# A change to a kernel

A Trainium2 kernel in raw Bass. Each change is traced through the code before it is run; then its result is given, and at the end why.

## The inputs

From the reference program:

~~~python
kernel_name = 'mk_xattn_ffn_d2_seqx_r8_87b434'
~~~

The reference program's inputs, by name, type and shape:

~~~text
x: float32 [32, 64, 512]
ctx_4096: float32 [32, 64, 512]
L0_xattn_Wq: float32 [512, 4096]
L0_xattn_bq: float32 [4096]
L0_xattn_Wkv: float32 [512, 2048]
L0_xattn_bkv: float32 [2048]
L0_xattn_Wo: float32 [4096, 512]
L0_xattn_bo: float32 [512]
L0_ffn_gate_w: float32 [512, 8]
L0_ffn_up_w: float32 [512, 1024]
L0_ffn_down_w: float32 [1024, 512]
L0_ffn_fc1_w: float32 [512, 256]
L0_ffn_fc2_w: float32 [256, 512]
L0_ffn_expert_w: float32 [256, 256]
L0_ffn_ln_gamma: float32 [512]
L0_ffn_ln_beta: float32 [512]
L1_xattn_wq: float32 [512, 512]
L1_xattn_wk: float32 [128, 512]
L1_xattn_wv: float32 [128, 512]
L1_xattn_wo: float32 [512, 512]
L1_xattn_ln_w: float32 [512]
L1_ffn_W_gate: float32 [512, 8]
L1_ffn_b_gate: float32 [8]
L1_ffn_W_e: float32 [8, 512, 512]
L1_ffn_b_e: float32 [8, 512]
~~~

## The kernel

This version passes the check below. Parts that the changes do not touch are left out, as marked.

~~~python
from collections import namedtuple
from contextlib import ExitStack
import concourse.bass as bass
from concourse import mybir
F32 = mybir.dt.float32
F16 = mybir.dt.float16
U32 = mybir.dt.uint32
ACT = mybir.ActivationFunctionType
ALU = mybir.AluOpType
AX = mybir.AxisListType
ds = bass.ds
P = 128
# ... lines 13 to 16 left out
NC = 4
# ... lines 18 to 40 left out
Place = namedtuple("Place", "qs PT ks qT kT V E PP on onh oT yn b_q b_kv b_tq b_tk b_s b_tp b_pv b_to b_y")
WQ, UP0, UP1, SMALL, DN0, DN1, FC2KV, WO = range(8)
PIECES = (WQ, UP0, UP1, SMALL, DN0, DN1, FC2KV, WO, 8, 9, 12, 13, 10, 11, 14, 15)
def build(nc, x, ctxT, wB, wX, biasB, bo, gam, bet, lnw, be, bg, w_split, out):
    with ExitStack() as stack:
# ... lines 46 to 49 left out
        banks = [stack.enter_context(nc.psum_tensor(f"bank{i}", [P, 512], F32))[:, :] for i in range(8)]
# ... lines 51 to 125 left out
            return cols.rearrange("p (g n) -> p g n", g=NG)
        def vhalves(cols):
            return cols.rearrange("p (b s n) -> p b s n", b=2, s=2)
        def ohalves(cols):
            return cols.bitcast(F16).rearrange("p (b s n) -> p b s n", b=2, s=2)
        def oturned(cols):
            return cols.bitcast(F16).rearrange("p (s u n) -> p s u n", s=4, u=2)
        def exps(cols):
            return cols.rearrange("p (k m) -> p k m", m=64)
        def phalves(cols):
            return cols.rearrange("p (k s m) -> p k s m", s=2, m=64)
        tmp = R2[:, 18432:20480].bitcast(F32).rearrange("p (i n) -> p i n", i=2)
        acc = R2[:, 20480:21504].bitcast(F32)
        REST = Place(qs=heads(R4[:, 4096:6144]), PT=R4[:, 4096:6144], ks=kheads(R4[:, 6144:7168]), qT=qturned(R4[:, 7168:9216]),
                     kT=kturned(R4[:, 9216:10240]), V=vhalves(R4[:, 10240:10752]), E=exps(R4[:, 10752:12800].bitcast(F32)),
                     PP=phalves(R2[:, 16384:18432]), on=R4[:, 12800:13312].bitcast(F32), onh=ohalves(R5[:, 0:512]),
                     oT=oturned(R5[:, 512:1024]), yn=yn, b_q=0, b_kv=1, b_tq=(4, 5), b_tk=6, b_s=(0, 1),
                     b_tp=((4, 5), (4, 5)), b_pv=6, b_to=7, b_y=7)
        V_odd = vhalves(R4[:, 11776:12288])
        LATER = REST._replace(qs=heads(CT0[:, 0:2048]))
        TILE1 = REST._replace(qT=qturned(R3[:, 3072:4096].bitcast(F16)), kT=kturned(R3[:, 1024:1536].bitcast(F16)),
                              PP=phalves(R3[:, 2048:3072].bitcast(F16)), onh=ohalves(R2[:, 16384:17408].bitcast(F32)),
                              oT=oturned(R2[:, 17408:18432].bitcast(F32)), yn=R3[:, 2560:3072], b_tq=(5, 0), b_tk=1)
        yn2 = R3[:, 1536:2048]
        y_last = R2[:, 15360:16384].bitcast(F32)
        T20 = parts(R1, 0, KC, P)
        TILE0 = Place(qs=heads(R1[:, 1024:3072]), PT=R1[:, 1024:3072], ks=kheads(R1[:, 3072:4096]), qT=qturned(R1[:, 4096:6144]),
                      kT=kturned(R1[:, 6144:7168]), V=vhalves(R1[:, 7168:7680]), E=exps(R3[:, 0:1024]),
                      PP=phalves(R3[:, 1024:2048].bitcast(F16)), on=R1[:, 7680:8192].bitcast(F32),
                      onh=ohalves(R3[:, 2048:2560]), oT=oturned(R3[:, 0:512]), yn=R1[:, 7168:8192].bitcast(F32),
# ... lines 156 to 161 stand in the diff
            if early(n):
                return [home(n).E[:, 8 * h:8 * h + 8, :] for h in range(2)]
            return [banks[i].rearrange("p (k m) -> p k m", m=64) for i in s_banks(n, b)]
        def home(n):
            if isinstance(n, int) and n < 3:
                return (TILE0, TILE1, REST)[n]
            return LATER
        def v_home(n, odd):
            return V_odd if odd and not early(n) else home(n).V
        raw_in = [sem("raw_in0"), sem("raw_in1")]
        x_in = [sem(f"x_in{c}") for c in range(NC)]
        const_in, out_done = sem("const_in"), sem("out_done")
        be_in = {e: sem(f"be_in{e}") for e in range(0, NE, 2)}
        w_scaled, w_hi, w_lo = sem("w_scaled"), sem("w_hi"), sem("w_lo")
        w0_hi, w0_lo = sem("w0_hi"), sem("w0_lo")
        kv0_in, q0_in, o0_in, ctx0_in, bias_in = (sem(n) for n in ("kv0_in", "q0_in", "o0_in", "ctx0_in", "bias_in"))
        ctx_hi, ctx_lo = sem("ctx_hi"), sem("ctx_lo")
        id_zero, id_ready, bias_ready, bo_added = sem("id_zero"), sem("id_ready"), sem("bias_ready"), sem("bo_added")
        n_bn, n_mv, n_arg, n_ln, n_r0, n_a, n_a2, n_b, n_r = (sem("n_" + s) for s in "bn mv arg ln r0 a a2 b r".split())
        fx_in = [sem(f"fx_in{t}") for t in range(TC)]
        n_xn, n_hi, n_lo, n_turned, n_stored = (sem("n_" + s) for s in "xn hi lo turned stored".split())
        p_mm, p_hi, p_lo = sem("p_mm"), sem("p_hi"), sem("p_lo")
        s_mm, s_max, s_sub, s_exp, s_sum, s_rec, s_prob, s_phi, s_plo = (
            sem("s_" + s) for s in "mm max sub exp sum rec prob phi plo".split())
        t_in = [sem("t_in0"), sem("t_in1")]
        o_mm, o_hi, o_lo = sem("o_mm"), sem("o_hi"), sem("o_lo")
        y_mm, y_add = sem("y_mm"), sem("y_add")
        u_mm, u_rel, u_sq, u_hi, u_lo = (sem("u_" + s) for s in "mm rel sq hi lo".split())
        g_mm, g_top, g_sum = sem("g_mm"), sem("g_top"), sem("g_sum")
        f_mm, f_rt, f_y, f_t, f_g, f_b, f_add = (sem("f_" + s) for s in "mm rt y t g b add".split())
        y_bn, y_mv, y_arg, y_ln, y_r0, y_a, y_a2, y_b, y_r = (sem("y_" + s) for s in "bn mv arg ln r0 a a2 b r".split())
        a_q, a_qhi, a_qlo, a_kv, a_kvhi, a_klo, a_kdup = (sem("a_" + s) for s in "q qhi qlo kv kvhi klo kdup".split())
        fn_in, an_in = sem("fn_in"), sem("an_in")
        q_in, k_in, pr_in = [sem("q_in0"), sem("q_in1")], sem("k_in"), sem("pr_in")
        a_tq, a_tqev, a_tk, a_tkev = (sem("a_" + s) for s in "tq tqev tk tkev".split())
        b_s, b_max, b_sub, b_exp, b_sum, b_rec, b_phi, b_plo = (
            sem("b_" + s) for s in "s max sub exp sum rec phi plo".split())
        b_t, b_tev, b_o, b_on, b_ohi, b_olo = (sem("b_" + s) for s in "t tev o on ohi olo".split())
        a_to, a_toev, a_y, a_add = (sem("a_" + s) for s in "to toev y add".split())
        r_mm, r_lg, r_top, r_idx, r_f, r_m1, r_m2, r_mask = (sem("r_" + s) for s in "mm lg top idx f m1 m2 mask".split())
# ... lines 202 to 209 left out
        def alone(eng, sem_, value):
            eng.wait_ge(sem_, value)
            eng.sem_inc(waits_passed, 1)
# ... lines 213 to 234 left out
        def _(sp):
# ... lines 236 to 301 left out
            def expert(e):
                ready(8 + e, 0, 2048, R1 if e < 4 else R2, 4096 * (e % 4), 2048, we_in[e])
# ... lines 304 to 349 left out
            def turn_q(n):
                sp.wait_ge(a_qlo, n + 1)
                sp.wait_ge(b_s, n * 2)
                for b in range(2):
                    sp.dma_start_transpose(REST.qT[:, b], home(n).qs[64 * b:64 * b + 64].rearrange("p h s d -> p (h s d)")).then_inc(q_in[b], 16)
# ... lines 355 to 397 left out
        def _(pool):
# ... lines 399 to 405 left out
            def split(conv, src, hi, lo, scale=WS, row_scale=None):
                if row_scale is None:
                    g.tensor_scalar(src, src, scale, 1.0, ALU.mult, ALU.mult).then_inc(w_scaled, 1)
                else:
                    for k in range(KC):
                        last = g.tensor_scalar(src[:, k * D:(k + 1) * D], src[:, k * D:(k + 1) * D],
                                               row_scale[:, k:k + 1], scale, ALU.mult, ALU.mult)
                    last.then_inc(w_scaled, 1)
                alone(pool, w_scaled, conv + 1)
                g.tensor_scalar(hi, src, 1.0, 1.0, ALU.mult, ALU.mult).then_inc(w_hi, 1)
                pool.wait_ge(w_hi, conv + 1)
                rest(src, hi, lo)
            def rest(src, hi, lo):
                for a in range(0, src.shape[1], FINE):
                    q = slice(a, a + FINE)
                    last = g.tensor_tensor(lo[:, q], src[:, q], hi[:, q], ALU.subtract)
# ... lines 422 to 426 left out
            def group_piece(k, slot, arrivals, par, j, src=None):
                alone(pool, raw_in[slot], arrivals * 16)
# ... lines 429 to 439 left out
            g.tensor_scalar(biases, biases, WS, 1.0, ALU.mult, ALU.mult).then_inc(bias_ready, 1)
# ... lines 441 to 443 left out
            for counted in (w_scaled, w_hi, w_lo):
                pool.sem_inc(counted, 7)
            def spare_piece(conv, slot, arrivals, stored, row_scale=None):
                alone(pool, raw_in[slot], arrivals * 16)
                src, hi, lo = raw[:, slot, :], staged[:, 0:2048], staged[:, 2048:4096]
                if row_scale is None:
                    g.tensor_scalar(src, src, WS, 1.0, ALU.mult, ALU.mult).then_inc(w_scaled, 1)
                else:
                    for k in range(KC):
                        last = g.tensor_scalar(src[:, k * D:(k + 1) * D], src[:, k * D:(k + 1) * D],
                                               row_scale[:, k:k + 1], WS, ALU.mult, ALU.mult)
                    last.then_inc(w_scaled, 1)
                if stored is not None:
                    alone(pool, st_out, stored * 16)
                alone(pool, w_scaled, conv + 1)
                g.tensor_scalar(hi, src, 1.0, 1.0, ALU.mult, ALU.mult).then_inc(w_hi, 1)
# ... lines 460 to 482 left out
                spare_piece(conv, conv % 2, conv // 2 - 1, NX - 3 + m)
            pool.wait_ge(y_mm, 8 * 16)
            g.memset(TILE0.ks[:, :, :, 3, :], 0.0).then_inc(z0_ready, 1)
            g.memset(TILE0.qs[:, :, 3, :], 0.0).then_inc(z0_ready, 1)
            pool.wait_ge(n_lo, attn_stat(0) + 1)
            pool.wait_ge(z0_ready, 2)
            g.memset(TILE0.V[64:P, :, 1, :], 0.0).then_inc(z0_ready, 1)
            pool.wait_ge(u_mm, 12 * NC)
            pool.wait_ge(g_mm, NC)
            pool.wait_ge(u_sq, 8 * NC)
            g.memset(REST.ks[:, :, :, 3, :], 0.0).then_inc(z_ready, 1)
            g.memset(REST.qs[:, :, 3, :], 0.0).then_inc(z_ready, 1)
            pool.wait_ge(z_ready, 3)
            g.memset(REST.V[64:P, :, 1, :], 0.0).then_inc(z_ready, 1)
            pool.wait_ge(z_ready, 4)
            pool.wait_ge(b_plo, 4)
            g.memset(V_odd[64:P, :, 1, :], 0.0).then_inc(z_ready, 1)
            pool.wait_ge(z_ready, 5)
            def add_experts(n):
                for e in range(1, NE):
                    pool.wait_ge(e_rel, n * NE + e + 1)
                    if e > 1:
                        pool.wait_ge(e_acc, n * (NE - 1) + e - 1)
                    g.tensor_tensor(acc, acc, tmp[:, e % 2, :], ALU.add).then_inc(e_acc, 1)
                pool.wait_ge(e_acc, n * (NE - 1) + NE - 1)
                xt = X[:, ds(n, 1), :].rearrange("p a d -> p (a d)")
                g.tensor_tensor(xt, xt, acc, ALU.add).then_inc(x_done, 1)
            add_experts(0)
            with pool.Fori(1, NT) as n:
                add_experts(n)
# ... lines 513 to 525 stand in the diff
            nc.scalar.activation(s[:, k:2 * k], s[:, 0:k], ACT.Ln).then_inc(sem_ln, 1)
            act.wait_ge(sem_ln, n + 1)
            nc.scalar.activation(s[:, 2 * k:3 * k], s[:, k:2 * k], ACT.Exp, scale=-0.5).then_inc(sem_r0, 1)
        cbn = cstat[:, 0:24].rearrange("p (t k) -> p t k", t=TC)
        cmv = cstat[:, 24:32].rearrange("p (t k) -> p t k", t=TC)
        croot = cstat[:, 32:56]
        def chunk_stats(dve, c, tile):
            for t in range(TC):
                nc.vector.bn_stats(cbn[:, t, :], tile(t)).then_inc(n_bn, 1)
            chunk_var(dve, c)
        def chunk_var(dve, c, first=None):
            first = c * TC if first is None else first
            for t in range(TC):
                alone(dve, n_bn, first + (t + 1))
                nc.vector.bn_aggr(cmv[:, t, :], cbn[:, t, :]).then_inc(n_mv, 1)
            dve.wait_ge(n_mv, first + TC)
            nc.vector.tensor_scalar(croot[:, 0:TC], cmv[:, :, 1], EPS, None, ALU.add).then_inc(n_arg, 1)
        def chunk_root(act, c):
            root(act, croot, TC, c, n_arg, n_ln, n_r0)
        def chunk_newton(dve, c):
            newton(dve, croot, TC, c, n_r0, n_a, n_a2, n_b, n_r)
        def chunk_xn(dve, n, t, xt, buf):
            if t >= 2:
                dve.wait_ge(n_lo, n - 1)
            nc.vector.tensor_scalar(buf[:, t % 2, :], xt, cmv[:, t, 0:1], croot[:, 5 * TC + t:5 * TC + t + 1],
                                    ALU.subtract, ALU.mult).then_inc(n_xn, 1)
        def tile_lo(dve, n, par, src, turned=None):
            dve.wait_ge(n_hi, n + 1)
            w(dve, n_turned, n - 1 if turned is None else turned)
            nc.vector.tensor_tensor(room(par)[:, 1, :], src, room(par)[:, 0, :], ALU.subtract).then_inc(n_lo, 1)
        def tile_hi(act, n, par, src, turned=None):
            act.wait_ge(n_xn, n + 1)
            w(act, n_turned, n - 1 if turned is None else turned)
            nc.scalar.activation(room(par)[:, 0, :], src, ACT.Copy).then_inc(n_hi, 1)
# ... lines 560 to 566 left out
        def tile_store(act, n, bank, dst):
            act.wait_ge(n_turned, n + 1)
            nc.scalar.activation(dst, banks16[bank][:, 0:2 * KC * P].rearrange("p (a n) -> p a n", a=2 * KC),
                                 ACT.Copy).then_inc(n_stored, 1)
        def norm_stats(dve, n, par, xt, rms=False):
            s = stat[:, 16 * par:16 * par + 16]
            nc.vector.bn_stats(s[:, 0:6], xt).then_inc(n_bn, 1)
            alone(dve, n_bn, n + 1)
            nc.vector.bn_aggr(s[:, 6:8], s[:, 0:6]).then_inc(n_mv, 1)
            dve.wait_ge(n_mv, n + 1)
            nc.vector.tensor_scalar(s[:, 8:9], s[:, 7:8], 1.0 + EPS if rms else 1.0, EPS * EPS if rms else EPS,
                                    ALU.mult, ALU.add).then_inc(n_arg, 1)
        def norm_root(act, n, par):
            root(act, stat[:, 16 * par + 8:16 * par + 14], 1, tile_root(n), n_arg, n_ln, n_r0)
        def norm_apply(dve, n, par, xt, buf):
            s = stat[:, 16 * par:16 * par + 16]
            newton(dve, s[:, 8:14], 1, tile_root(n), n_r0, n_a, n_a2, n_b, n_r)
            nc.vector.tensor_scalar(buf, xt, s[:, 6:7], s[:, 13:14], ALU.subtract, ALU.mult).then_inc(n_xn, 1)
# ... lines 585 to 591 left out
        def _(pe):
# ... lines 593 to 629 left out
            def b_pv(s, jb):
# ... lines 631 to 635 left out
                elif not (isinstance(s, int) and s == 0):
# ... lines 637 to 674 left out
            def b_step(s, c, par, last, norm=None, split=None):
# ... lines 676 to 681 left out
                early = isinstance(s, int) and s < 2
# ... lines 683 to 685 left out
                if last:
                    for t in range(TC):
                        out(t)
                    b_pv(s, 0)
                    b_pv(s, 1)
                    turn(0)
                    turn(1)
                    b_pv(s, 2)
                    b_pv(s, 3)
# ... lines 695 to 714 left out
                b_pv(s, 0)
                b_pv(s, 1)
                proj(4)
                b_pv(s, 2)
                b_pv(s, 3)
                proj(5)
                if early:
# ... lines 722 to 790 left out
            def project(n, ctx_t, tt):
                pl = home(n)
# ... lines 793 to 797 left out
                group3(banks[pl.b_q], [(lambda p, k=k: tt[:, p, k, :], lambda p, k=k: Wq1[:, p, k, :]) for k in range(KC)], a_q)
                group3(banks[pl.b_kv][:, 0:256], [(lambda p, k=k: ctx_t(p, k), lambda p, k=k: Wkv1[:, p, k, :])
                                                  for k in range(KC)], a_kv)
            def turn_q(n):
                pe.wait_ge(a_qlo, n + 1)
                pl = home(n)
                for t in range(16):
                    bank, k = pl.b_tq[t // 8], t % 8
                    last = pe.transpose(banks16[bank][:, k * P:(k + 1) * P],
                                        pl.qs[:, 2 * t:2 * t + 2].rearrange("p h s d -> p (h s d)"), ident)
                last.then_inc(a_tq, 1)
            def turn_k(n):
                pe.wait_ge(a_kdup, n + 1)
                for g in range(NG):
                    last = pe.transpose(banks16[home(n).b_tk][:, g * P:(g + 1) * P], home(n).ks[:, g].rearrange("p j s d -> p (j s d)"), ident)
                last.then_inc(a_tk, 1)
            def scores(n, b):
# ... lines 815 to 819 left out
                    if n < 2:
                        pe.wait_ge(a_tqev, n + 1)
                        pe.wait_ge(a_tkev, n + 1)
                    else:
                        pe.wait_ge(k_in, (n - 1) * 16)
                elif n < 2:
                    pe.wait_ge(b_sub, n * 2 + 1)
                else:
                    pe.wait_ge(b_plo, n * 2)
                    pe.wait_ge(b_tev, 4)
                if n >= 2:
                    pe.wait_ge(q_in[b], (n - 1) * 16)
                pl = home(n)
                for blk in range(16):
                    j, g = blk % 2, blk // 2
                    rows = slice(64 * j, 64 * j + 48)
                    last = pe.matmul(banks[s_banks(n, b)[j]][:, g * 64:(g + 1) * 64],
                                     pl.qT[rows, b, 2 * g:2 * g + 2, :].rearrange("p t l -> p (t l)"),
                                     pl.kT[rows, g, b * 64:(b + 1) * 64], start=True, stop=True)
                last.then_inc(b_s, 1)
            def turn_p(n, b):
                pe.wait_ge(b_plo, n * 2 + b + 1)
                if b == 1:
                    pe.wait_ge(b_tev, n * 2 + 1)
                for blk in range(16):
                    last = pe.transpose(banks16[home(n).b_tp[b][blk // 8]][:, (blk % 8) * P:(blk % 8 + 1) * P],
                                        home(n).PP[:, blk].rearrange("p s m -> p (s m)"), ident)
                last.then_inc(b_t, 1)
            def weigh_v(n, b):
                if n < 2:
# ... lines 850 to 856 stand in the diff
                    g = blk % NG
                    for p in range(2):
                        last = pe.matmul(banks[pl.b_pv][:, blk * 16:(blk + 1) * 16], pl.PT[:, blk * P:(blk + 1) * P],
                                         v_home(n, n % 2)[:, b, p, g * 16:(g + 1) * 16], start=(p == 0), stop=(p == 1))
                last.then_inc(b_o, 1)
            def turn_o(n):
                pe.wait_ge(b_olo, n * 2 + 2)
                for b in range(2):
                    for p in range(2):
                        for q in range(2):
                            k = b * 4 + p * 2 + q
                            last = pe.transpose(banks16[home(n).b_to][:, k * P:(k + 1) * P], home(n).onh[:, b, p, q * P:(q + 1) * P], ident)
                last.then_inc(a_to, 1)
            def output(n):
                pe.wait_ge(a_toev, n + 1)
                group3(banks[home(n).b_y], [(lambda p, qu=qu: home(n).oT[:, 2 * p + qu // 2, qu % 2, :], lambda p, qu=qu: Wo1[:, p, qu, :])
                                  for qu in range(4)], a_y)
            def gate(n, tt):
                if n < 1:
                    pe.wait_ge(n_stored, ffn_turn(n) + 1)
                else:
                    pe.wait_ge(fn_in, n * 16)
                pe.wait_ge(a_add, n + 1)
                group3(banks[7][:, 0:NE], [(lambda p, k=k: tt[:, p, k, :], lambda p, k=k: Wg1[:, p, k, :])
                                           for k in range(KC)], r_mm)
            def expert(n, e, tt):
                if isinstance(n, int) and n == 0:
                    pe.wait_ge(we_in[e], 16)
                    pe.wait_ge(f_y, NT)
                if not (isinstance(n, int) and n == 0 and e < 2):
                    pe.wait_ge(e_bias, n * NE + e - 1)
                group3(banks[2 + e % 2], [(lambda p, k=k: tt[:, p, k, :], lambda p, k=k: We[e][:, p, k, :])
                                          for k in range(KC)], e_mm)
# ... lines 890 to 993 left out
        def _(act):
            sc = nc.scalar
# ... lines 996 to 998 left out
            def w0_part(dst, src):
                sc.activation(dst, src, ACT.Copy, scale=WS).then_inc(w0_hi, 1)
# ... lines 1001 to 1003 left out
            sc.activation(CT[:, 0, 0].rearrange("p k n -> p (k n)"), raw[:, 1, :], ACT.Copy).then_inc(ctx_hi, 1)
# ... lines 1005 to 1007 left out
            def proj_hi(s, g, j, place=None):
                alone(act, p_mm, s * 6 + (j if place is None else place) + 1)
                if j < 4:
                    sc.activation(qT[:, 0, :, j, :], banks[j % 2].rearrange("p (b l) -> p b l", l=64), ACT.Identity, bias=bias_col(g * HG, j)).then_inc(p_hi, 1)
                elif j == 4:
                    sc.activation(kT[:, 0, :], banks[0], ACT.Identity, bias=bias_col(g, 32)).then_inc(p_hi, 1)
                else:
                    v = banks[1].rearrange("p (t d) -> p t d", t=TC)
                    for odd in range(2):
                        for half in range(2):
                            last = sc.activation(V[64 * half:64 * half + 64, odd:BC:2, 0, :],
                                                 v[64 * odd:64 * odd + 64], ACT.Copy, scale=UN)
                    last.then_inc(p_hi, 1)
            def o_part(s, g, jb):
                alone(act, o_mm, s * 4 + jb + 1)
                sc.activation(oT[:, 0, :, jb * P:(jb + 1) * P], banks[6 + jb % 2].rearrange("p (h n) -> p h n", h=HG), ACT.Identity,
                              bias=bias_col(g, 40)).then_inc(o_hi, 1)
            def b_step(s, g, gn, last, norm=None):
# ... lines 1026 to 1031 left out
                def turned_x(t):
                    if norm is not None and norm < NT:
                        x_turned(norm + t, t)
                    elif norm is not None:
                        tile_store(act, norm + t, 2 + t % 2, T1[:, :, :, t * P:(t + 1) * P].rearrange("p s k n -> p (s k) n"))
                def exp(hf):
                    act.wait_ge(s_sub, s * 2 + hf + 1)
                    e = Eb[:, 8 * hf:8 * hf + 8, :]
                    sc.activation(e, e, ACT.Exp, scale=SC0).then_inc(s_exp, 1)
                def phi(hf):
                    act.wait_ge(s_prob, s * 2 + hf + 1)
                    w(act, t_in[hf], s * 16)
                    sc.activation(PPb[:, 8 * hf:8 * hf + 8, 0, :], Eb[:, 8 * hf:8 * hf + 8, :], ACT.Copy).then_inc(s_phi, 1)
# ... lines 1045 to 1070 left out
                early = isinstance(s, int) and s < NC - 1
                exp(0)
                exp(1)
                if early:
# ... lines 1075 to 1077 left out
                if early:
# ... lines 1079 to 1082 left out
                    sc.activation(CT[:, s + 1, 0].rearrange("p k n -> p (k n)"), raw[:, s % 2, :], ACT.Copy).then_inc(ctx_hi, 1)
# ... lines 1084 to 1148 left out
            def job(c, q):
                kind, m = JOBS[q]
                act.wait_ge(u_mm, c * 12 + q + 1)
                if kind == UP:
                    sc.activation(rel[:, m % 2, :], banks[q % 2], ACT.Relu, scale=UN).then_inc(u_rel, 1)
                    act.wait_ge(u_sq, c * 8 + m + 1)
                    sc.activation(hT[:, 0, m, :], h32, ACT.Copy).then_inc(u_hi, 1)
                else:
                    dst = (xlT if kind == FC1 else eoT)[:, 0, m, :]
                    sc.activation(dst, banks[q % 2], ACT.Copy, scale=UN).then_inc(u_hi, 1)
# ... lines 1159 to 1192 left out
            def expert(n, e):
                act.wait_ge(e_bias, n * NE + e + 1)
                if e == 0:
                    act.wait_ge(r_mask, n + 1)
                    w(act, x_done, n)
                dst = acc if e == 0 else tmp[:, e % 2, :]
                sc.activation(dst, tmp[:, e % 2, :], ACT.Relu, scale=msk[:, 16 + e:17 + e]).then_inc(e_rel, 1)
            def project_hi(n):
                pl = home(n)
# ... lines 1202 to 1204 left out
                q = banks[pl.b_q].rearrange("p (h d) -> p h d", h=32)
                sc.activation(pl.qs[:, :, 0, :], q, ACT.Copy)
                sc.activation(pl.qs[:, :, 2, :], q, ACT.Copy).then_inc(a_qhi, 1)
                act.wait_ge(a_kv, n + 1)
                k = banks[pl.b_kv][:, 0:P].rearrange("p (g d) -> p g d", g=NG)
                sc.activation(pl.ks[:, :, 0, 0, :], k, ACT.Copy)
                sc.activation(pl.ks[:, :, 0, 1, :], k, ACT.Copy)
                for b in range(2):
                    for half in range(2):
                        last = sc.activation(v_home(n, n % 2)[64 * half:64 * half + 64, b, 0, :],
                                             banks[pl.b_kv][64 * b:64 * b + 64, P:2 * P], ACT.Copy, scale=UN)
                last.then_inc(a_kvhi, 1)
            def turned_q(n):
                pl = home(n)
                act.wait_ge(a_tq, n + 1)
                for h in range(2):
                    last = sc.activation(pl.qT[:, :, 8 * h:8 * h + 8, :].rearrange("p b t l -> p t b l"),
                                         banks16[pl.b_tq[h]].rearrange("p (t b l) -> p t b l", t=8, b=2), ACT.Copy)
                last.then_inc(a_tqev, 1)
            def turned_k(n):
                act.wait_ge(a_tk, n + 1)
                sc.activation(home(n).kT, banks16[home(n).b_tk].rearrange("p (t n) -> p t n", t=8), ACT.Copy).then_inc(a_tkev, 1)
            def exponentials(n, b):
                m = n * 2 + b + 1
                act.wait_ge(b_sub, m)
                for S in s_parts(n, b):
                    last = sc.activation(S, S, ACT.Exp, scale=SC1)
                last.then_inc(b_exp, 1)
                act.wait_ge(b_exp, m)
                if n >= 2:
                    w(act, pr_in, (m - 5) * 16)
                for h, S in enumerate(s_parts(n, b)):
                    last = sc.activation(home(n).PP[:, 8 * h:8 * h + 8, 0, :], S, ACT.Copy, scale=PS)
                last.then_inc(b_phi, 1)
            def turned_p(n, b):
                act.wait_ge(b_t, n * 2 + b + 1)
                if b == 1:
                    act.wait_ge(b_o, n * 2 + 1)
                for h in range(2):
                    last = sc.activation(home(n).PT[:, h * 1024:(h + 1) * 1024], banks16[home(n).b_tp[b][h]], ACT.Copy)
# ... lines 1245 to 1251 stand in the diff
                    last = sc.activation(home(n).oT[:, :, :, b * 64:(b + 1) * 64],
                                         banks16[home(n).b_to][:, b * 512:(b + 1) * 512].rearrange("p (s u l) -> p s u l", s=4, u=2),
                                         ACT.Copy)
# ... lines 1255 to 1262 stand in the diff
            def step_one():
                n = 1
                exponentials(n, 0)
                y_root(NT - 2)
                norm_store(ffn_turn(0), 0)
                turned_p(n, 0)
                exponentials(n, 1)
                norm_store(attn_turn(2), 1)
                out_hi(n, 0)
                expert(0, 0)
                y_root(NT - 1)
                expert(0, 1)
                turned_p(n, 1)
                norm_root(act, attn_stat(n + 2), 1)
                out_hi(n, 1)
                act.wait_ge(b_o, n * 2 + 2)
                project_hi(n + 1)
                expert(0, 2)
# ... lines 1281 to 1286 stand in the diff
                more, norm = n < NT - 1, n < NT - 2
                norm_hi(n - 1)
                for e in (5, 6, 7):
                    expert(n - 2, e)
                exponentials(n, 1)
                if more:
                    project_hi(n + 1)
                expert(n - 1, 0)
                out_hi(n, 0)
                expert(n - 1, 1)
                if norm:
                    norm_root(act, attn_stat(n + 2), 1)
                expert(n - 1, 2)
                out_hi(n, 1)
                turned_o(n)
                if norm:
# ... lines 1303 to 1308 stand in the diff
                job(c, 0)
                y_root(c * TC - 1)
                job(c, 1)
                job(c, 2)
                job(c, 3)
                act.wait_ge(w_lo, LAST_CONV)
                exponentials(0, 0)
                for q in range(4, 8):
                    job(c, q)
                turned_p(0, 0)
                job(c, 8)
                exponentials(0, 1)
                job(c, 9)
                norm_root(act, attn_stat(1), 1)
                out_hi(0, 0)
                job(c, 10)
                act.wait_ge(fx_in[1], 48)
                tile_hi(act, attn_stat(1), 1, TILE1.yn, 0)
                turned_p(0, 1)
                job(c, 11)
                out_hi(0, 1)
                tile_store(act, attn_turn(1), 0, T20.rearrange("p s k n -> p (s k) n"))
                turned_o(0)
                norm_root(act, attn_stat(2), 1)
                y_root(c * TC)
                project_hi(1)
                tile_hi(act, attn_stat(2), 1, yn2, attn_turn(1) + 1)
                norm_root(act, ffn_stat(0), 0)
                turned_q(1)
                y_root(c * TC + 1)
# ... lines 1339 to 1355 left out
        def _(dve):
# ... lines 1357 to 1361 left out
            def w0_rest(n, dst, src, hi):
                dve.wait_ge(w0_hi, n)
                v.scalar_tensor_tensor(out=dst, in0=src, scalar=WS, in1=hi, op0=ALU.mult, op1=ALU.subtract).then_inc(w0_lo, 1)
            w0_rest(1, WBkv[0][:, 1].rearrange("p k n -> p (k n)"), raw_kv0, WBkv[0][:, 0].rearrange("p k n -> p (k n)"))
            dve.wait_ge(ctx_hi, 1)
            v.tensor_tensor(CT[:, 0, 1].rearrange("p k n -> p (k n)"), raw[:, 1, :],
                            CT[:, 0, 0].rearrange("p k n -> p (k n)"), ALU.subtract).then_inc(ctx_lo, 1)
# ... lines 1369 to 1386 left out
            def lo(dst, src, bias, hi, done):
                v.scalar_tensor_tensor(out=dst, in0=src, scalar=bias, in1=hi, op0=ALU.add, op1=ALU.subtract).then_inc(done, 1)
            def proj_lo(s, g, j, place=None):
# ... lines 1390 to 1392 left out
                elif j == 4:
                    lo(kT[:, 1, :], banks[0], bias_col(g, 32), kT[:, 0, :], p_lo)
                else:
                    vv = banks[1].rearrange("p (t d) -> p t d", t=TC)
                    for odd in range(2):
                        h = slice(64 * odd, 64 * odd + 64)
                        last = v.scalar_tensor_tensor(out=V[0:64, odd:BC:2, 1, :], in0=vv[h], scalar=UN,
                                                      in1=V[h, odd:BC:2, 0, :], op0=ALU.mult, op1=ALU.subtract)
                    last.then_inc(p_lo, 1)
            def b_step(s, c, g, gn, last, norm=None, first_again=False):
                first = None if norm is None else norm % NT
                def stats():
                    if isinstance(s, int) and s == NG * NC - 2:
                        chunk_stats(dve, NC, x_tile)
                    elif norm is not None:
# ... lines 1408 to 1423 left out
                def shift(hf):
# ... lines 1425 to 1429 left out
                    v.tensor_tensor(Eb[:, blocks(hf), :], S, wide(smx[:, blocks(hf)]), ALU.subtract).then_inc(s_sub, 1)
                def prob(hf):
# ... lines 1432 to 1438 left out
                    v.scalar_tensor_tensor(out=Eb[:, blocks(hf), :], in0=Eb[:, blocks(hf), :], scalar=PS,
                                           in1=wide(recs), op0=ALU.mult, op1=ALU.mult).then_inc(s_prob, 1)
                def plo(hf):
                    dve.wait_ge(s_phi, s * 2 + hf + 1)
                    v.tensor_tensor(PPb[:, blocks(hf), 1, :], Eb[:, blocks(hf), :], PPb[:, blocks(hf), 0, :],
                                    ALU.subtract).then_inc(s_plo, 1)
# ... lines 1445 to 1449 left out
                def add(s, c, t):
# ... lines 1451 to 1454 left out
                    v.scalar_tensor_tensor(out=xt, in0=banks[6 + t % 2], scalar=UN2, in1=xt,
                                           op0=ALU.mult, op1=ALU.add).then_inc(y_add, 1)
# ... lines 1457 to 1485 left out
                early = isinstance(s, int) and s < 2
# ... lines 1487 to 1504 left out
                if isinstance(s, int) and s < NC - 1:
                    proj(1)
                    dve.wait_ge(ctx_hi, s + 2)
                    v.tensor_tensor(CT[:, s + 1, 1].rearrange("p k n -> p (k n)"), raw[:, s % 2, :],
                                    CT[:, s + 1, 0].rearrange("p k n -> p (k n)"), ALU.subtract).then_inc(ctx_lo, 1)
# ... lines 1510 to 1526 left out
                if early:
# ... lines 1528 to 1567 left out
            def y_stats(n):
                dve.wait_ge(f_y, n + 1)
                v.bn_stats(ystat[:, 0:6], y_tile(n)).then_inc(y_bn, 1)
                alone(dve, y_bn, n + 1)
# ... lines 1572 to 1574 left out
            def y_norm(n):
                newton(dve, ystat[:, 8:14], 1, n, y_r0, y_a, y_a2, y_b, y_r)
                y = y_tile(n)
                v.tensor_scalar(y, y, ystat[:, 6:7], ystat[:, 13:14], ALU.subtract, ALU.mult).then_inc(f_t, 1)
                dve.wait_ge(f_t, n + 1)
                v.tensor_tensor(y, y, gamb, ALU.mult).then_inc(f_g, 1)
# ... lines 1581 to 1586 left out
            def job(c, q):
# ... lines 1588 to 1590 left out
                if kind == UP:
                    dve.wait_ge(u_rel, c * 8 + m + 1)
                    w(dve, u_lo, c * 12 + q)
                    v.tensor_tensor(h32, rel[:, m % 2, :], rel[:, m % 2, :], ALU.mult).then_inc(u_sq, 1)
                    dve.wait_ge(u_hi, c * 12 + q + 1)
                    v.tensor_tensor(hT[:, 1, m, :], h32, hT[:, 0, m, :], ALU.subtract).then_inc(u_lo, 1)
                else:
                    dst = xlT if kind == FC1 else eoT
                    dve.wait_ge(u_hi, c * 12 + q + 1)
                    v.scalar_tensor_tensor(out=dst[:, 1, m, :], in0=banks[q % 2], scalar=UN,
                                           in1=dst[:, 0, m, :], op0=ALU.mult, op1=ALU.subtract).then_inc(u_lo, 1)
            def gate_sums(c):
                alone(dve, g_mm, c + 1)
# ... lines 1604 to 1607 left out
                for t in range(TC):
                    mm = v.tensor_scalar(rsum[:, t:t + 1], m8[:, t * NE:t * NE + 1],
                                         m8[:, t * NE + 1:t * NE + 2], UN2, ALU.add, ALU.mult)
                mm.then_inc(g_sum, 1)
            def y_of(c, t):
# ... lines 1613 to 1618 left out
                v.tensor_scalar(part, banks[bf], rsum[:, t:t + 1], None, ALU.mult).then_inc(f_rt, 1)
                dve.wait_ge(f_rt, n + 1)
                v.scalar_tensor_tensor(out=y_tile(n), in0=banks[bd], scalar=UN, in1=part, op0=ALU.mult, op1=ALU.add).then_inc(f_y, 1)
# ... lines 1622 to 1665 left out
            def mask_of(n):
                dve.wait_ge(r_mm, n + 1)
                v.scalar_tensor_tensor(out=lgt, in0=banks[7][:, 0:NE], scalar=UN, in1=bgb,
                                       op0=ALU.mult, op1=ALU.add).then_inc(r_lg, 1)
                alone(dve, r_lg, n + 1)
                v.max(m8[:, 0:8], lgt).then_inc(r_top, 1)
                alone(dve, r_top, n + 1)
# ... lines 1673 to 1676 left out
                v.tensor_scalar(msk[:, 0:8], iota8, idxf[:, 0:1], 0.5, ALU.is_equal, ALU.mult).then_inc(r_m1, 1)
                v.tensor_scalar(msk[:, 8:16], iota8, idxf[:, 1:2], 0.5, ALU.is_equal, ALU.mult).then_inc(r_m2, 1)
# ... lines 1679 to 1682 left out
            def expert(n, e):
                if isinstance(n, int) and n == 0 and e in (0, 2, 4):
                    dve.wait_ge(be_in[e], 16)
                    if e == 4:
                        dve.wait_ge(be_in[6], 16)
                dve.wait_ge(e_mm, n * NE + e + 1)
                if e == 2:
                    dve.wait_ge(e_rel, n * NE + 1)
                elif e > 2:
                    dve.wait_ge(e_acc, n * (NE - 1) + e - 2)
                else:
                    w(dve, e_acc, n * (NE - 1))
                v.scalar_tensor_tensor(out=tmp[:, e % 2, :], in0=banks[2 + e % 2], scalar=UN, in1=beb[:, e, :],
                                       op0=ALU.mult, op1=ALU.add).then_inc(e_bias, 1)
            def q_lo(n):
                pl = home(n)
                dve.wait_ge(a_qhi, n + 1)
                v.tensor_tensor(pl.qs[:, :, 1, :], banks[pl.b_q].rearrange("p (h d) -> p h d", h=32), pl.qs[:, :, 0, :],
                                ALU.subtract).then_inc(a_qlo, 1)
            def kv_lo(n, odd=False):
                pl = home(n)
                ks, V = pl.ks, v_home(n, odd)
# ... lines 1705 to 1707 left out
                v.tensor_tensor(ks[:, :, 0, 2, :], banks[pl.b_kv][:, 0:P].rearrange("p (g d) -> p g d", g=NG),
                                ks[:, :, 0, 0, :], ALU.subtract)
                for b in range(2):
                    h = slice(64 * b, 64 * b + 64)
                    last = v.scalar_tensor_tensor(out=V[0:64, b, 1, :], in0=banks[pl.b_kv][h, P:2 * P], scalar=UN,
                                                  in1=V[h, b, 0, :], op0=ALU.mult, op1=ALU.subtract)
                last.then_inc(a_klo, 1)
                alone(dve, a_klo, n + 1)
                v.tensor_copy(ks[:, :, 1, 0:3, :], ks[:, :, 0, 0:3, :]).then_inc(a_kdup, 1)
            def wide(cols, k):
                return cols.unsqueeze(2).to_broadcast([P, cols.shape[1], k])
            def less_max(n, b):
                dve.wait_ge(b_s, n * 2 + b + 1)
                S = [banks[i].rearrange("p (k m) -> p k m", m=64) for i in s_banks(n, b)]
                for h in range(2):
                    last = v.tensor_reduce(smx[:, 8 * h:8 * h + 8], S[h], AX.X, ALU.max)
                last.then_inc(b_max, 1)
                dve.wait_ge(b_max, n * 2 + b + 1)
                for h, E in enumerate(s_parts(n, b)):
                    last = v.tensor_tensor(E, S[h], wide(smx[:, 8 * h:8 * h + 8], 64), ALU.subtract)
                last.then_inc(b_sub, 1)
            def row_sums(n, b):
                dve.wait_ge(b_exp if early(n) else b_phi, n * 2 + b + 1)
                for h, E in enumerate(s_parts(n, b)):
                    last = v.tensor_reduce(smx[:, 16 + 8 * h:24 + 8 * h], E, AX.X, ALU.add)
                last.then_inc(b_sum, 1)
            def reciprocals(n, b):
                dve.wait_ge(b_sum, n * 2 + b + 1)
                v.reciprocal(smx[:, 32:48], smx[:, 16:32]).then_inc(b_rec, 1)
            def probs_lo(n, b):
                PP = home(n).PP
                dve.wait_ge(b_phi, n * 2 + b + 1)
                for h, E in enumerate(s_parts(n, b)):
                    k = slice(8 * h, 8 * h + 8)
                    last = v.scalar_tensor_tensor(out=PP[:, k, 1, :], in0=E, scalar=PS, in1=PP[:, k, 0, :],
                                                  op0=ALU.mult, op1=ALU.subtract)
                last.then_inc(b_plo, 1)
            def out_scale(n, b):
# ... lines 1746 to 1766 stand in the diff
                row_sums(n, 0)
                reciprocals(n, 0)
                probs_lo(n, 0)
                y_of(NC - 1, TC - 1)
                less_max(n, 1)
                y_norm(NT - 2)
                y_add_to_x(NT - 2)
                mask_of(0)
                row_sums(n, 1)
                probs_lo(n, 1)
                y_stats(NT - 1)
                expert(0, 0)
                out_scale(n, 0)
                out_lo(n, 0)
                reciprocals(n, 1)
                expert(0, 1)
                y_norm(NT - 1)
                y_add_to_x(NT - 1)
                norm_stats(dve, attn_stat(n + 2), 1, x_tile(n + 2), True)
                out_scale(n, 1)
                out_lo(n, 1)
                q_lo(n + 1)
                expert(0, 2)
                kv_lo(n + 1)
# ... lines 1791 to 1798 stand in the diff
                norm_apply(dve, ffn_stat(n - 1), 0, x_tile(n - 1), yn)
                row_sums(n, 0)
                ffn_lo(n - 1)
                reciprocals(n, 0)
                probs_lo(n, 0)
                expert(n - 2, 6)
                expert(n - 2, 7)
                less_max(n, 1)
                mask_of(n - 1)
                row_sums(n, 1)
                probs_lo(n, 1)
                expert(n - 1, 0)
                if more:
                    q_lo(n + 1)
                    kv_lo(n + 1, not odd)
                out_scale(n, 0)
                out_lo(n, 0)
                reciprocals(n, 1)
                expert(n - 1, 1)
                if norm:
                    norm_stats(dve, attn_stat(n + 2), 1, x_tile(n + 2), True)
                expert(n - 1, 2)
                out_scale(n, 1)
                out_lo(n, 1)
                if norm:
# ... lines 1824 to 1832 stand in the diff
                job(c, 0)
                y_stats(c * TC - 1)
                job(c, 1)
                job(c, 2)
                dve.wait_ge(w_lo, LAST_CONV)
                less_max(0, 0)
                job(c, 3)
                y_norm(c * TC - 1)
                job(c, 4)
                y_add_to_x(c * TC - 1)
                job(c, 5)
                row_sums(0, 0)
                reciprocals(0, 0)
                probs_lo(0, 0)
                job(c, 6)
                less_max(0, 1)
                job(c, 7)
                norm_stats(dve, attn_stat(1), 1, x_tile(1), True)
                job(c, 8)
                row_sums(0, 1)
                probs_lo(0, 1)
                gate_sums(c)
                job(c, 9)
                out_scale(0, 0)
                norm_apply(dve, attn_stat(1), 1, x_tile(1), TILE1.yn)
                out_lo(0, 0)
                reciprocals(0, 1)
                job(c, 10)
                tile_lo(dve, attn_stat(1), 1, TILE1.yn, 0)
                job(c, 11)
# ... lines 1863 to 1873 left out
                add_out(0)
# ... lines 1875 to 1938 left out
~~~

## The check

Each version is built for the chip and then run in the instruction-level simulator with its race detector on. The run must end, and the outputs must be finite and agree with the reference within bounds. A version can fail by a data race, a semaphore race, a deadlock, NaN or inf, wrong values, a read of memory that it has not written, or a refusal by the build. The simulator fills memory that was never written with NaN and refuses most reads of bytes that still belong to an earlier tile.

## Change 1, to the kernel above

~~~diff
--- before.py
+++ after.py
@@ -156,6 +156,8 @@
                       b_q=2, b_kv=3, b_tq=(0, 1), b_tk=4, b_s=(2, 3), b_tp=((6, 7), (6, 7)), b_pv=4, b_to=5, b_y=4)
         def early(n):
             return isinstance(n, int) and n < 2
+        def scaled(n):
+            return home(n).on if early(n) else banks[home(n).b_pv][:, 0:256]
         def s_banks(n, b):
             return home(n).b_s if early(n) or b == 0 else (4, 5)
         def s_parts(n, b):
@@ -513,13 +515,20 @@
         def newton(dve, s, k, n, sem_r0, sem_a, sem_a2, sem_b, sem_r):
             v_, r0, a_, b_, r_ = (s[:, m * k:(m + 1) * k] for m in (0, 2, 3, 4, 5))
             dve.wait_ge(sem_r0, n + 1)
-            nc.vector.tensor_tensor(a_, v_, r0, ALU.mult).then_inc(sem_a, 1)
-            dve.wait_ge(sem_a, n + 1)
-            nc.vector.tensor_tensor(b_, a_, r0, ALU.mult).then_inc(sem_a2, 1)
+            if k == 1:
+                dve.sem_inc(sem_a, 1)
+                nc.vector.tensor_scalar(b_, v_, r0, r0, ALU.mult, ALU.mult).then_inc(sem_a2, 1)
+            else:
+                nc.vector.tensor_tensor(a_, v_, r0, ALU.mult).then_inc(sem_a, 1)
+                dve.wait_ge(sem_a, n + 1)
+                nc.vector.tensor_tensor(b_, a_, r0, ALU.mult).then_inc(sem_a2, 1)
             dve.wait_ge(sem_a2, n + 1)
             nc.vector.tensor_scalar(a_, b_, -0.5, 1.5, ALU.mult, ALU.add).then_inc(sem_b, 1)
             dve.wait_ge(sem_b, n + 1)
-            nc.vector.tensor_tensor(r_, r0, a_, ALU.mult).then_inc(sem_r, 1)
+            if k == 1:
+                nc.vector.tensor_scalar(r_, r0, a_, None, ALU.mult).then_inc(sem_r, 1)
+            else:
+                nc.vector.tensor_tensor(r_, r0, a_, ALU.mult).then_inc(sem_r, 1)
             dve.wait_ge(sem_r, n + 1)
         def root(act, s, k, n, sem_arg, sem_ln, sem_r0):
             act.wait_ge(sem_arg, n + 1)
@@ -850,7 +859,9 @@
                     pe.wait_ge(b_tev, n * 2 + b + 1)
                 else:
                     pe.wait_ge(pr_in, (n * 2 + b - 3) * 16)
-                if b == 1 or n >= 2:
+                if n >= 2:
+                    pe.wait_ge(b_olo, n * 2 + b)
+                elif b == 1:
                     pe.wait_ge(b_on, n * 2 + b)
                 pl = home(n)
                 for blk in range(16):
@@ -1245,7 +1256,7 @@
                 last.then_inc(b_tev, 1)
             def out_hi(n, b):
                 act.wait_ge(b_on, n * 2 + b + 1)
-                sc.activation(home(n).onh[:, b, 0, :], home(n).on, ACT.Copy).then_inc(b_ohi, 1)
+                sc.activation(home(n).onh[:, b, 0, :], scaled(n), ACT.Copy).then_inc(b_ohi, 1)
             def turned_o(n):
                 act.wait_ge(a_to, n + 1)
                 for b in range(2):
@@ -1255,8 +1266,6 @@
                 last.then_inc(a_toev, 1)
             def norm_hi(n):
                 norm_root(act, ffn_stat(n), 0)
-                if n > 0:
-                    expert(n - 1, 4)
                 if n >= 2:
                     act.wait_ge(fn_in, (n - 1) * 16)
                 tile_hi(act, ffn_stat(n), 0, yn, ffn_turn(0) + 1)
@@ -1281,6 +1290,7 @@
                 turned_o(n)
                 tile_hi(act, attn_stat(n + 2), 1, yn, attn_turn(2) + 1)
                 expert(0, 3)
+                expert(0, 4)
                 act.wait_ge(a_y, n + 1)
                 exponentials(2, 0)
             def attn_step(n):
@@ -1303,6 +1313,7 @@
                     act.wait_ge(an_in, (n - 1) * 16)
                     tile_hi(act, attn_stat(n + 2), 1, yn, 0)
                 expert(n - 1, 3)
+                expert(n - 1, 4)
                 if more:
                     exponentials(n + 1, 0)
             def ffn_last(c):
@@ -1746,21 +1757,18 @@
                 pl = home(n)
                 dve.wait_ge(b_o, n * 2 + b + 1)
                 dve.wait_ge(b_rec, n * 2 + b + 1)
-                v.tensor_tensor(pl.on.rearrange("p (k d) -> p k d", d=16), banks[pl.b_pv][:, 0:256].rearrange("p (k d) -> p k d", d=16),
+                v.tensor_tensor(scaled(n).rearrange("p (k d) -> p k d", d=16), banks[pl.b_pv][:, 0:256].rearrange("p (k d) -> p k d", d=16),
                                 wide(smx[:, 32:48], 16), ALU.mult).then_inc(b_on, 1)
             def out_lo(n, b):
                 pl = home(n)
                 dve.wait_ge(b_ohi, n * 2 + b + 1)
-                v.tensor_tensor(pl.onh[:, b, 1, :], pl.on, pl.onh[:, b, 0, :], ALU.subtract).then_inc(b_olo, 1)
+                v.tensor_tensor(pl.onh[:, b, 1, :], scaled(n), pl.onh[:, b, 0, :], ALU.subtract).then_inc(b_olo, 1)
             def add_out(n):
                 dve.wait_ge(a_y, n + 1)
                 xt = x_tile(n)
                 v.scalar_tensor_tensor(out=xt, in0=banks[home(n).b_y], scalar=UN2, in1=xt, op0=ALU.mult, op1=ALU.add).then_inc(a_add, 1)
                 alone(dve, a_add, n + 1)
                 norm_stats(dve, ffn_stat(n), 0, xt, False)
-            def add_and_mean(n):
-                add_out(n)
-                expert(n - 1, 4)
             def step_one():
                 n = 1
                 y_stats(NT - 2)
@@ -1791,8 +1799,9 @@
                 norm_apply(dve, attn_stat(n + 2), 1, x_tile(n + 2), yn)
                 tile_lo(dve, attn_stat(n + 2), 1, yn, 0)
                 expert(0, 3)
+                expert(0, 4)
                 less_max(2, 0)
-                add_and_mean(n)
+                add_out(n)
             def attn_step(n, odd):
                 more, norm = has(n, -1), has(n, -2)
                 expert(n - 2, 5)
@@ -1824,9 +1833,10 @@
                     norm_apply(dve, attn_stat(n + 2), 1, x_tile(n + 2), yn)
                     tile_lo(dve, attn_stat(n + 2), 1, yn, 0)
                 expert(n - 1, 3)
+                expert(n - 1, 4)
                 if more:
                     less_max(n + 1, 0)
-                add_and_mean(n)
+                add_out(n)
             def ffn_lo(n):
                 tile_lo(dve, ffn_stat(n), 0, yn, 0)
             def ffn_last(c):
~~~

### Trace

1. Hunks in order.
- `scaled(n)`: `home(n).on` for early tiles, else `banks[b_pv][:, 0:256]`.
- `newton`: with `k == 1`, `b_` comes from one `tensor_scalar` with `r0` twice, `sem_a` from a `dve.sem_inc`, and `r_` from a `tensor_scalar`.
- `weigh_v`: for n >= 2 the wait is `b_olo >= n*2+b`; otherwise `b_on` at b == 1.
- `out_hi`, `out_scale`, `out_lo`: use `scaled(n)`.
- `norm_hi`: loses `expert(n-1, 4)`. ACT `step_one` and `attn_step` gain expert 4 right after expert 3.
- DVE: `add_and_mean` goes. Expert 4 follows expert 3 in both steps, then `less_max`, then `add_out`.

2. Which bank is `scaled(n)`? `REST` has `b_pv=6`, and `LATER` replaces only `qs`, so it is bank 6 for n >= 2. `early(n)` tests `isinstance(n, int)`, so a register n on DVE selects PSUM as well. Tiles 0 and 1 keep `on`. All engines choose alike.

3. Operands. `out_scale` for n >= 2 has one PSUM input (bank 6), `smx` from SBUF, and fp32 output to PSUM. The Trainium skill's PSUM page allows VectorE 4-byte PSUM writes and at most one PSUM tensor input. Input and output are element-for-element the same addresses. `out_lo` reads bank 6 and SBUF `onh`, and writes SBUF. ACT reads bank 6 into fp16 SBUF. All are legal.

4. Order around bank 6 at n = 2. `weigh_v(2,0)` waits `b_olo >= 4`; `out_lo(1,1)` is the fourth increment. It ends with `b_o = 5`. `out_scale(2,0)` waits 5 and gives `b_on = 5`. `out_hi(2,0)` waits `b_on >= 5`, reads, and gives `b_ohi = 5`. `out_lo(2,0)` waits `b_ohi >= 5`, reads, and gives `b_olo = 5`. `weigh_v(2,1)` waits `b_olo >= 2*2+1 = 5`. Hence PE writes bank 6 only after both readers. At n = 15, b = 1 the wait is 31, which is `out_lo(15,0)`. DVE is already held by `b_ohi` while ACT reads, so no ACT/DVE collision occurs in that bank.

5. Does another user write bank 6 while it holds the scaled rows? For n >= 2: q and kv use 0 and 1; scores use (0,1) and (4,5); experts use 2 and 3; gate, `b_to` and `b_y` use 7. `b_tk=6` belongs to PE `turn_k`, while `scores` for n >= 2 waits DMA arrivals `k_in` and `q_in`. P also arrives through `pr_in`. By the printed assignments, bank 6 carries only the PV product.

6. Does losing `b_on` for n >= 2 open anything? `out_lo` comes after `out_hi`, which waited `b_on`, so the new wait implies the old one.

7. Can the stronger wait close a cycle? `weigh_v(n,1)` now needs ACT `out_hi(n,0)`, which sits after `exponentials(n,1)`, `project_hi(n+1)` and `expert(n-1,0)`. The old wait already needed DVE `out_scale(n,0)`, which follows `probs_lo(n,1)`, DVE `expert(n-1,0)`, `q_lo(n+1)` and `kv_lo(n+1)`. Those need ACT's `b_phi` and `a_qhi`/`a_kvhi`. The remaining ACT expert 0 needs `e_bias` (issued earlier by DVE), `r_mask` (from `mask_of(n-1)`, earlier) and `x_done`, which comes from tile n-2 whose e = 7 ReLU is earlier on ACT. PE owes nothing new. The chain ends.

8. `newton`, k = 1. `b_ = (v_*r0)*r0`, the same value as before. Both pointer scalars are fp32 SBUF columns of the `stat` or `ystat` slices. The `sem_a2` wait precedes the read of `b_`, and `sem_b` precedes the use of `a_` as pointer scalar. `r_ = r0*a_`, then the `sem_r` wait. The skill's VectorE page warns that a statistic used as a scalar without a semaphore reads stale; here every such link has its wait, and `r0` is covered by `sem_r0`.

9. Is the sequencer increment of `sem_a` racy? `sem_a` is waited only in the k > 1 branch. There the earlier engine increment was waited before `newton` proceeded, and `sem_inc` runs in program order on DVE's sequencer. Counts stay one per call: after call n the value is n+1. `y_a` now has no waiter. `a_` is no longer written early, and its only write reads `b_` after `sem_a2`. No second meaning for any value arises.

10. Expert counts. DVE order for tile n-1 is 0,1,2,3,4 in `attn_step(n)`, then 5,6,7 in `attn_step(n+1)`; ACT is the same. At n = 2: tile 0 experts 0 to 3 and now 4 in `step_one`; `attn_step(2)` runs `expert(0,5)` on DVE, and `norm_hi(1)` then (5,6,7) on ACT. No double, no gap. At n = 15 expert(14,4) is inside the step, and a tail call `norm_hi(15)` would formerly have supplied it. The tail itself is left out; tile 15's own experts are not affected by the removed line.

11. `tmp` reuse. DVE expert 4 writes `tmp[0]` after `e_acc >= 7m+2`, meaning Pool added e = 2. Pool's e = 2 add needs `e_rel >= 8m+3`, ACT expert 2, issued earlier. ACT expert 4 waits `e_bias >= 8m+5`. Pool's e = 4 add waits `e_rel >= 8m+5`. This holds for m = 0, a middle m and m = 14.

12. Can DVE expert 4 block ahead of `less_max(n+1,0)` and `add_out(n)`? It needs `e_mm`. PE's expert 4 waits `e_bias >= 8m+3`, satisfied by expert 2. Earlier PE work could be `output(n)`, which needs `a_toev` from `turned_o(n)`, before expert 3 on ACT; or `scores(n+1,0)`, whose printed waits are DMA arrivals. `gate(n)` waits `a_add` and, from n = 1, `fn_in` for that tile's FFN norm, which DVE applied only after the old expert 4; so it could not have stood before PE expert 4. `scores(n+1,1)` needs `b_plo` of (n+1,0), also after the old position. PE's step order is left out, but these limits exclude the obvious cycles.

13. First trip of expert 4: DVE waits `be_in[4]` and `be_in[6]`, PE waits `we_in[4]`. If SP gated one of these loads on `a_add >= 2`, or on something from `exponentials(2,0)`, the moved call would deadlock. The SP gates are left out. R2 offsets 0 to 16384 hold experts 4 to 7, and `TILE1.onh`/`oT` lie above 16384, so no printed region ties expert 4's weights to the output of tile 1. This stays open without evidence against it.

14. ACT side in `step_one`: expert 4 now precedes `act.wait_ge(a_y, 2)`. That wait protects `REST.PP` against `TILE1.oT`, and still precedes `exponentials(2,0)`. In `norm_hi`, `norm_root` then `tile_hi` keep their own waits `n_arg`, `n_xn` and `fn_in`; no wait that they need went with the removed expert.

15. Weighing. No printed line gives a race, stale value or illegal operand. The riskiest new access is the ACT and DVE reading of scaled rows in bank 6 before PE overwrites it, closed by `pe.wait_ge(b_olo, n * 2 + b)`. The residual risk is a deadlock through unseen PE or SP order around expert 4. The forecast is a pass.

Verdict before the run: it passes the check (chance of passing: 80 in 100).

### Result

The version passed the check. It also gave the right result on a Trainium2 chip.

## Why change 1 passed

A near version deadlocked:

~~~text
DeadlockException: Deadlock detected!
simulate(): machine quiescent with 49 timeline(s) still parked — deadlock:
  core 0 I-16735: parked on SemWait { wait: SyncWait { sync_type: semaphore, id: 141, ant_name: Some("n_xn"), wait_mode: sem_ge_imm, wait_value: Some(30), wait_reg: None }, receive_overhead_ns: 4 }
  core 0 I-19880: parked on SemWait { wait: SyncWait { sync_type: semaphore, id: 133, ant_name: Some("n_a"), wait_mode: sem_ge_imm, wait_value: Some(9), wait_reg: None }, receive_overhead_ns: 7 }
[cut]
~~~

From that version to this one:

~~~diff
--- before.py
+++ after.py
@@ -517,5 +517,5 @@
             dve.wait_ge(sem_r0, n + 1)
             if k == 1:
-                alone(dve, sem_r0, n + 1)
+                dve.sem_inc(sem_a, 1)
                 nc.vector.tensor_scalar(b_, v_, r0, r0, ALU.mult, ALU.mult).then_inc(sem_a2, 1)
             else:
@@ -525,9 +525,8 @@
             dve.wait_ge(sem_a2, n + 1)
             nc.vector.tensor_scalar(a_, b_, -0.5, 1.5, ALU.mult, ALU.add).then_inc(sem_b, 1)
+            dve.wait_ge(sem_b, n + 1)
             if k == 1:
-                alone(dve, sem_b, n + 1)
                 nc.vector.tensor_scalar(r_, r0, a_, None, ALU.mult).then_inc(sem_r, 1)
             else:
-                dve.wait_ge(sem_b, n + 1)
                 nc.vector.tensor_tensor(r_, r0, a_, ALU.mult).then_inc(sem_r, 1)
             dve.wait_ge(sem_r, n + 1)
~~~

The easiest place to break is the count of `sem_a` in `newton`. The shortened `k == 1` branch no longer has the `tensor_tensor` that incremented it. `chunk_newton` and `norm_apply` both pass `n_a` as `sem_a`, with k = `TC` and k = 1, and both number their calls in one series. The `k > 1` branch still runs `dve.wait_ge(sem_a, n + 1)`, so every call numbered before such a wait must add one, whichever branch it takes. `dve.sem_inc(sem_a, 1)` keeps that count.

The near version had `alone(dve, sem_r0, n + 1)` in that place, and `alone` increments `waits_passed`, not `sem_a`. Its message shows a park on `n_a` at 9. That is a `k > 1` call with n = 8, whose own increment cannot make up for the one that the earlier `k = 1` call left out. The park on `n_xn` at 30 fits `act.wait_ge(n_xn, n + 1)` in `tile_hi`, likely downstream of the stopped Vector queue. The rule comes from the code: a semaphore that is waited for at the absolute target `n + 1` needs its count to rise by one for each numbered call up to that wait.

The data are safe too. `sem_r0`, `sem_a2` and `sem_b` are each waited before their result is read; the skill's VectorE page warns of stale reads of a [P, 1] scalar operand without a semaphore. The run on the chip also gave the right result.

The trace in hindsight. Step 9 decided it: "Counts stay one per call: after call n the value is n+1". It names the line whose absence stopped the near version, though not the mix of k = 1 and k > 1 calls on `n_a`.

Step 12 is false in "`scores(n+1,1)` needs `b_plo` of (n+1,0), also after the old position". `pe.wait_ge(b_plo, n * 2)` with n+1 asks for 2n+2, which `probs_lo(n, 1)` supplies, before the old position. That exclusion therefore did not hold.

Steps 12 and 13 rested on PE and SP orders that are left out, and step 10 on an unprinted tail. The pass and the chip run settle those doubts for this build: the moved expert 4 closes no cycle.

To carry over. When a branch drops an instruction that incremented a semaphore, list every caller that passes that semaphore and check that each numbered call still adds one, because another branch may wait on the absolute count.
